# A change to a kernel

A Trainium2 kernel in Tile. Each change is traced through the code before it is run; then its result is given, and at the end why.

## The inputs

From the reference program:

~~~python
kernel_name = 'mk_conv_preact_d2_conv_nchw32_f4a4f8'
def setup_inputs(seed: int = 0):
    np.random.seed(seed)
    _w = jnp.asarray
    def _rec_inputs():
        import jax
        import jax.numpy as jnp
        _gk = jax.random.key(seed)
        x = 0.007807 + 0.1251 * jax.random.normal(jax.random.fold_in(_gk, 1), (32, 32, 128, 128), jnp.float32)
        return x
    x = _rec_inputs()
    def _L0_conv_setup():
        import jax, jax.numpy as jnp
        import numpy as np
        NUM_ITER = 5
        B_S, C, N_C = (32, 32, 128)
        key = jax.random.key(seed)
        X = jax.random.normal(key, (B_S, C, N_C, N_C), dtype=jnp.float32)
        A = jnp.einsum('bcij,bckj->bcik', X, X) / N_C
        A = A + 0.001 * jnp.eye(N_C, dtype=jnp.float32)
        return {'A': A}
    _L0_conv_all = _L0_conv_setup()
    _L0_conv_in = {k: v for k, v in _L0_conv_all.items() if k in ()}
    del _L0_conv_all
    def _L1_conv_setup():
        import jax, jax.numpy as jnp
        import numpy as np
        M1 = 32
        M2 = 32
        key = jax.random.key(seed)
        k1, k2, k3 = jax.random.split(key, 3)
        in_ch, out_ch = (32, 32)
        scale = 1.0 / (in_ch * out_ch)
        x = jax.random.normal(k1, (8, in_ch, 256, 256), dtype=jnp.float32)
        weights1 = scale * jax.random.uniform(k2, (in_ch, out_ch, M1, M2), dtype=jnp.float32)
        weights2 = scale * jax.random.uniform(k3, (in_ch, out_ch, M1, M2), dtype=jnp.float32)
        return {'x': x, 'weights1': weights1, 'weights2': weights2}
    _L1_conv_all = _L1_conv_setup()
    _L1_conv_in = {k: v for k, v in _L1_conv_all.items() if k in ('weights1', 'weights2', )}
    del _L1_conv_all
    return {
        "x": x,
        "L1_conv_weights1": _L1_conv_in["weights1"],
        "L1_conv_weights2": _L1_conv_in["weights2"],
    }
~~~

## The kernel

This version passes the check below.

~~~python
from contextlib import ExitStack
import concourse.bass as bass
import concourse.tile as tile
from concourse import mybir
from concourse.masks import make_identity
from concourse._compat import with_exitstack
F32 = mybir.dt.float32
AF = mybir.ActivationFunctionType
ALU = mybir.AluOpType
AX = mybir.AxisListType
PSUM = bass.MemoryType.PSUM
DRAM = bass.MemoryType.DRAM
P = 128
B = 32
C = 32
G = 16
LANES, LESS = 9, 5
FAR, NEAR = 27 / 9, 25 / 5
GROUPS = (20, 7, 3, 2)
QA = 3 + 12 ** (1 / 3)
QR = 2 * QA - 9
QD = 39 / QA
MS = 1 / QR
EYE = QD * MS * MS
QF = EYE / (36 / 16)
EYE_V = 3 * MS
EYE_Q = 36 / 39 * MS
QS = 16 / 39 * MS
TURNED = QS / MS
FIRST = GROUPS[0] - 1
MORE = FIRST * 8 + 6
NB = 8
EPS = 1e-5
K = 64
KK = 16
L = 32
T_FW = slice(0, 64)
T_FH = slice(64, 192)
T_IH = slice(192, 320)
T_IW = slice(320, 576)
T_COLS = 576
class InOrder:
    def __init__(self, tc):
        self.tensor, self.vector, self.scalar, self.gpsimd, self.sync = (
            Engine(tc, getattr(tc.nc, n)) for n in ("tensor", "vector", "scalar", "gpsimd", "sync")
        )
class Engine:
    def __init__(self, tc, engine):
        self.tc, self.engine = tc, engine
    def __getattr__(self, name):
        issue = getattr(self.engine, name)
        def issued(*args, **kw):
            return self.tc.keep_in_program_order(issue(*args, **kw))
        return issued
@with_exitstack
def conv_preact_kernel(
    ctx: ExitStack,
    tc: tile.TileContext,
    x: bass.AP,
    xt_in: bass.AP,
    xs_in: bass.AP,
    wk: bass.AP,
    table: bass.AP,
    out: bass.AP,
):
    nc = InOrder(tc)
    const = ctx.enter_context(tc.tile_pool(name="const", bufs=1))
    dram = ctx.enter_context(tc.tile_pool(name="dram", bufs=1, space=DRAM))
    tab = const.tile([P, T_COLS], F32, name="tab")
    nc.sync.dma_start(out=tab, in_=table)
    ident = const.tile([P, P], F32, name="ident")
    make_identity(tc.nc, ident)
    eye1 = const.tile([P, 1, P], F32, name="eye")
    nc.vector.tensor_scalar_mul(eye1[:, 0, :], ident, EYE)
    eye = eye1.to_broadcast([P, 4, P])
    eyes = []
    for n, f in (("v", EYE_V), ("q", EYE_Q), ("p", EYE_V * TURNED)):
        e = const.tile([P, 1, P], F32, name=f"eye_{n}")
        nc.vector.tensor_scalar_mul(e[:, 0, :], ident, f)
        eyes.append(e.to_broadcast([P, 4, P]))
    eye_v, eye_q, eye_p = eyes
    avg_mean = const.tile([P, P], F32, name="avg_mean")
    nc.vector.memset(avg_mean, -1.0 / 512)
    avg_v = const.tile([P, 1], F32, name="avg_v")
    nc.vector.memset(avg_v, 0.5 / (P * P))
    avg_0 = const.tile([P, 1], F32, name="avg_0")
    nc.vector.memset(avg_0, -P * P / 256)
    mid = [dram.tile([P, C, P], F32, name=f"mid{b}", tag=f"mid{b}") for b in range(B)]
    xs, od = [], []
    for i, n in enumerate(GROUPS):
        few = n <= NB
        shape = [KK // 2, P, n, 64] if few else [KK, P, B, 32]
        if i == len(GROUPS) - 1:
            od.append(dram.tile([4, KK, 16 * n, 64], F32, name=f"od{i}", tag=f"od{i}"))
            continue
        xs.append(dram.tile(shape, F32, name=f"xs{i}", tag=f"xs{i}"))
        shape = [KK, 4, 32, 8 * C] if few else [KK, 4, B, L * C]
        od.append(dram.tile(shape, F32, name=f"od{i}", tag=f"od{i}"))
    where = [(i, b) for i, n in enumerate(GROUPS) for b in range(n)]
    stp = ctx.enter_context(tc.tile_pool(name="stp", bufs=4))
    up = ctx.enter_context(tc.tile_pool(name="up", bufs=1))
    sp = ctx.enter_context(tc.tile_pool(name="sp", bufs=1))
    small = ctx.enter_context(tc.tile_pool(name="small", bufs=1))
    sets = ctx.enter_context(tc.tile_pool(name="sets", bufs=1))
    ps8 = ctx.enter_context(tc.tile_pool(name="ps8", bufs=8, space=PSUM))
    first = ExitStack()
    early = first.enter_context(tc.tile_pool(name="early", bufs=1, side="right"))
    modes = inv = None
    diags, plain = [], []
    def change():
        nonlocal modes, inv, early
        first.close()
        early = None
        modes = ctx.enter_context(tc.tile_pool(name="modes", bufs=1, side="right"))
        inv = ctx.enter_context(tc.tile_pool(name="inv", bufs=1, side="right"))
        for i in range(2):
            diags.append(modes.tile([P, 2048], F32, name=f"diag{i}"))
            plain.append(modes.tile([P, 1024], F32, name=f"plain{i}"))
    tail = False
    def page(name):
        return modes.tile([P, 1024], F32, tag="page", name=name, bufs=3)
    def bank():
        return ps8.tile([P, 4, P], F32, tag="ps", name="ps")
    def warm(n):
        ps = bank()
        for _ in range(n):
            nc.tensor.matmul(ps, ident, tab[:, 0:512], start=True, stop=True)
    def root(v, n, s):
        s0 = small.tile([P, n], F32, tag="root_0", name="root_0")
        nc.scalar.activation(s0, v, AF.Sqrt)
        yield
        q = small.tile([P, n], F32, tag="root_1", name="root_1")
        nc.vector.reciprocal(q, s0)
        nc.vector.tensor_mul(q, q, v)
        nc.vector.tensor_tensor(q, q, s0, ALU.add)
        nc.vector.tensor_scalar_mul(s, q, 0.5)
    def moments(st, ms, tag):
        n = st.shape[1]
        f = st.rearrange("p g (e t) -> p g e t", t=3)
        nc.vector.tensor_reduce(ms, f[:, :, :, 1], AX.X, ALU.add)
        yield from pause
        pm = bank()[:, 0, 0:n]
        nc.tensor.matmul(pm, avg_mean, ms, start=True, stop=True)
        nm = small.tile([P, n], F32, tag=f"{tag}_nm", name=f"{tag}_nm", bufs=2)
        nc.vector.tensor_scalar_mul(nm, pm, 2.0)
        d = small.tile([P, n, 2], F32, tag=f"{tag}_d", name=f"{tag}_d")
        nc.vector.tensor_tensor(
            d, f[:, :, :, 1], nm[:, :, None].to_broadcast([P, n, 2]), ALU.add
        )
        nc.vector.tensor_mul(d, d, d)
        nc.vector.scalar_tensor_tensor(d, d, 128.0, f[:, :, :, 2], ALU.mult, ALU.add)
        return nm, d
    pause = (None, None)
    def kept(issued):
        return issued
    def prep(bs, made):
        n = len(bs)
        nc_, ng = n * C, n * G
        first_b = bs[0]
        st = small.tile([P, ng, 6], F32, tag="a_st", name=f"a_st{first_b}", bufs=2)
        tiles = []
        parts = [(b, i) for b in bs for i in range(C // 4)]
        ahead = 3 if first_b else 8
        def load(k):
            b, i = parts[k]
            if first_b or i < 4:
                t = stp.tile([P, 2, 2 * P], F32, tag="xs", name=f"xs{b}_{i}")
            else:
                t = four("turn", True).rearrange("p (j c) x -> p j (c x)", j=2)
            src = xs_in[b, :, 2 * i : 2 * i + 2].rearrange("p g h c -> p g (h c)")
            kept(nc.scalar.dma_start(out=t, in_=src))
            tiles.append(t)
        for k in range(ahead):
            load(k)
        yield
        for k in range(len(parts)):
            for j in range(2):
                nc.vector.bn_stats(st[:, 2 * k + j, :], tiles[k][:, j, :])
            yield
            if k + ahead < len(parts):
                load(k + ahead)
        ms = small.tile([P, ng], F32, tag="a_ms", name=f"a_ms{first_b}")
        nm, d = yield from moments(st, ms, "a")
        yield from pause
        pq = bank()[:, 0, 0:nc_]
        nc.tensor.matmul(pq, avg_mean, d.rearrange("p g c -> p (g c)"), start=True, stop=True)
        if not first_b:
            warm(5)
        v = small.tile([P, nc_ + ng], F32, tag="a_v", name=f"a_v{first_b}")
        nc.vector.tensor_scalar_mul(v[:, 0:nc_], pq, -512 / (P * P))
        yield
        vg = small.tile([P, ng], F32, tag="a_vg", name=f"a_vg{first_b}")
        nc.vector.tensor_reduce(
            vg, v[:, 0:nc_].rearrange("p (g c) -> p g c", c=2), AX.X, ALU.add
        )
        nc.vector.tensor_scalar(v[:, nc_:], vg, 0.5, EPS, ALU.mult, ALU.add)
        yield
        s = small.tile([P, nc_ + ng], F32, tag="a_r_s", name=f"a_r_s{first_b}", bufs=2)
        yield from root(v, nc_ + ng, s)
        iv = small.tile([P, nc_ + ng], F32, tag="a_inv", name=f"a_inv{first_b}")
        nc.vector.reciprocal(iv, s)
        yield
        sc = small.tile([P, nc_], F32, tag="a_sc", name=f"a_sc{first_b}", bufs=2)
        nc.vector.tensor_scalar_mul(sc, iv[:, 0:nc_], MS / P)
        off = small.tile([P, ng, 2], F32, tag="a_off", name=f"a_off{first_b}", bufs=2)
        nc.vector.tensor_tensor(
            off,
            sc.rearrange("p (g c) -> p g c", c=2),
            nm[:, :, None].to_broadcast([P, ng, 2]),
            ALU.mult,
        )
        off = off.rearrange("p g c -> p (g c)")
        sn = small.tile([P, nc_], F32, tag="a_t_s", name=f"a_t_s{first_b}", bufs=3)
        for k, b in enumerate(bs):
            g, c = slice(k * G, k * G + G), slice(k * C, k * C + C)
            made[b] = (nm[:, g], sc[:, c], off[:, c], sn[:, c])
        yield
        nn = small.tile([P, ng, 2], F32, tag="a_d", name=f"a_n{first_b}")
        nc.vector.tensor_tensor(
            nn,
            s[:, 0:nc_].rearrange("p (g c) -> p g c", c=2),
            iv[:, nc_:, None].to_broadcast([P, ng, 2]),
            ALU.mult,
        )
        nn = nn.rearrange("p g c -> p (g c)")
        for far in sorted({is_far(b) for b in bs}):
            of = [k for k, b in enumerate(bs) if is_far(b) == far]
            c = slice(of[0] * C, of[-1] * C + C)
            f = EYE_Q * QS if far else EYE * QF
            nc.vector.tensor_scalar_mul(nn[:, c], nn[:, c], P * (1.5 / f) ** 2)
        yield
        yield from root(nn, nc_, sn)
        yield
    rooms = dict(b=(4, 6), xt=(10, 5), x=(3, 2), r=(4, 0), v=(3, 2), w=(3, 2), q=(4, 2))
    rooms.update(my=(4, 3), mb=(2, 4), t=(3, 2), y4=(2, 2), turn=(0, 4))
    turns = dict.fromkeys(rooms, 0)
    def four(tag, more):
        n, m = rooms[tag]
        shape = [P, 4, 2, P] if tag == "my" else [P, 4, P]
        if more:
            turns[tag] += 1
            if turns[tag] % (n + m) >= n:
                return early.tile(shape, F32, tag=tag + "_early", name=tag, bufs=m)
        return sets.tile(shape, F32, tag=tag, name=tag, bufs=n)
    def taken(ps, tag, more, f=1.0):
        t = four(tag, more)
        if f == 1.0:
            nc.scalar.copy(t, ps)
        else:
            nc.scalar.mul(t, ps, f)
        return t
    def plus(ps, f, t, tag, more):
        s = four(tag, more)
        nc.vector.scalar_tensor_tensor(s, ps, f, t, ALU.mult, ALU.add)
        return s
    def blocks(t):
        return t.rearrange("p c x -> p (c x)").rearrange("p (a c j) -> p a c j", a=4, c=4)
    def minus(eye, m, t):
        nc.gpsimd.tensor_tensor(t, eye, m, ALU.subtract)
        return t
    def products(lhsT, rhs):
        ps = bank()
        for j in range(4):
            nc.tensor.matmul(ps[:, j, :], lhsT[:, j], rhs[:, j], start=True, stop=True)
        return ps
    def transposed(t):
        ps = bank()
        for j in range(4):
            nc.tensor.transpose(ps[:, j, :], t[:, j, :], ident)
        return ps
    def is_far(b):
        return 0 < b < FIRST
    def has_more(b, g):
        return b * (C // 4) + g < MORE
    raw = {}
    def fetch(b, g):
        queue = nc.sync if is_far(b) else nc.scalar
        xt, t = four("xt", has_more(b, g)), four("b", has_more(b, g))
        kept(queue.dma_start(out=t, in_=x[b, :, 4 * g : 4 * g + 4, :]))
        kept(queue.dma_start(out=xt, in_=xt_in[b, :, 4 * g : 4 * g + 4, :]))
        raw[b, g] = xt, t
    norms = []
    def staged(b, g, nm, sc, off, sn):
        m = four("x", has_more(b, g))
        xt, mb = raw.pop((b, g))
        def on_scalar(t, x, offset, scale, c):
            c = slice(c, c + 1)
            kept(
                nc.scalar.activation(t, x, AF.Identity, bias=offset[:, c], scale=scale[:, c])
            )
        for j in range(4):
            c = 4 * g + j
            if j < 2 or not is_far(b):
                kept(
                    nc.gpsimd.tensor_scalar(
                        m[:, j, :],
                        xt[:, j, :],
                        nm[:, c // 2 : c // 2 + 1],
                        sc[:, c : c + 1],
                        ALU.add,
                        ALU.mult,
                    )
                )
            else:
                on_scalar(m[:, j, :], xt[:, j, :], off, sc, c)
            on_scalar(mb[:, j, :], mb[:, j, :], off, sc, c)
            yield
        v = minus(eye_v, mb, four("v", True)) if is_far(b) else None
        ready.append((xt, m, mb, v))
        yield
    def near_quartic(m, mb, more):
        v = plus(m, -QA * MS, products(mb, m), "v", more)
        yield
        r = four("r", more)
        nc.gpsimd.tensor_tensor(r, mb, eye, ALU.add)
        yield
        w = plus(transposed(v), 1.0, r, "w", more)
        yield from rest
        q = plus(products(v, w), QF / (16 * MS**4), eye, "q", more)
        yield from rest
        return q
    def turned(ps, more):
        t = four("turn", more)
        nc.vector.transpose(blocks(t), ps.rearrange("p c (i b) -> p b c i", b=4))
        return t
    def away(t):
        held = dram.tile([P, 512], F32, name="turn", tag="turn", bufs=12)
        kept(nc.sync.dma_start(out=held, in_=t.rearrange("p c x -> p (c x)")))
        return held
    def back(held, tag, more):
        t = four(tag, more)
        src = held.rearrange("(a i) (b x) -> (i b) a x", a=4, b=4)
        into = t.rearrange("p c x -> p (c x)").rearrange("p (a x) -> p a x", a=4)
        kept(nc.sync.dma_start(out=into, in_=src))
        return t
    def by_rows(t):
        return blocks(t).rearrange("p a c j -> p c a j")
    def far_quartic(m, mb, v, f, later, more):
        ps = products(m, mb)
        held = away(turned(ps, more))
        if later:
            yield
        nc.vector.scalar_tensor_tensor(v, ps, 1 / (9 * MS), v, ALU.mult, ALU.add)
        if not later:
            yield
        minus(eye_q, m, m)
        yield
        w = back(held, "w", more)
        yield
        yield from rest
        q = plus(products(v, by_rows(w)), 9 / (39 * MS**2 * f**2), m, "q", more)
        yield from rest
        return q
    rest = (None, None)
    def newton(g, sn, xt, m, mb, v, far, more):
        qf, et, eye_t = (QS, EYE_Q, eye_q) if far else (QF, EYE, eye)
        if far:
            q = yield from far_quartic(m, mb, v, 1.0, False, more)
        else:
            q = yield from near_quartic(m, mb, more)
        my = four("my", more)
        y = my[:, :, 0, :]
        nc.scalar.mul(y, products(q, mb if far else m), 1 / (MS * qf))
        yield from rest
        m = my[:, :, 1, :]
        ps = products(y, q) if far else products(q, y)
        if far:
            held = away(turned(ps, more))
            yield
            nc.scalar.mul(m, ps, MS / qf)
            yield
            mb = back(held, "mb", more)
            yield from rest
            yield from rest
            v = four("r", more)
            form = "p c (a j) -> p c a j"
            minus(eye_p.rearrange(form, a=4), by_rows(mb), v.rearrange(form, a=4))
            q = yield from far_quartic(m, by_rows(mb), v, TURNED, True, more)
            w, y4 = four("t", more), four("y4", more)
            nc.scalar.mul(w, products(q, by_rows(mb)), 1 / (MS * qf * TURNED))
            ps = products(q, y)
            for j in range(4):
                c = 4 * g + j
                nc.scalar.mul(y4[:, j, :], ps[:, j, :], sn[:, c : c + 1])
        else:
            nc.scalar.mul(m, ps, MS / qf)
            yield from rest
            mb = taken(transposed(m), "mb", more)
            yield from rest
            q = yield from near_quartic(m, mb, more)
            both = [bank().rearrange("p (j k) x -> p j k x", k=2) for _ in range(2)]
            for j in range(4):
                nc.tensor.matmul(both[j // 2][:, j % 2], q[:, j], my[:, j], start=True, stop=True)
            w, y4 = four("t", more), four("y4", more)
            for h in range(2):
                nc.scalar.mul(w[:, 2 * h : 2 * h + 2, :], both[h][:, :, 1, :], 1 / (MS * qf))
            for j in range(4):
                c = 4 * g + j
                nc.scalar.mul(y4[:, j, :], both[j // 2][:, j % 2, 0, :], sn[:, c : c + 1])
        yield from rest
        t = plus(products(w, q), -0.5 * et / (1.5 * qf), eye_t, "t", more)
        yield from rest
        ps = products(y4, t) if far else products(t, y4)
        nc.vector.tensor_tensor(xt, ps, xt, ALU.add)
        if not todo and lanes.count(None) == LANES - 1:
            warm(2)
        yield
    folds = {}
    settled = []
    def settle(b, g, st, xt):
        kept(nc.sync.dma_start(out=mid[b][:, 4 * g : 4 * g + 4, :], in_=xt))
        if g % 2 == 0:
            folds[b, g // 2] = sets.tile([P, 8, P], F32, tag="fold", name=f"fold{b}_{g}", bufs=3)
        f = folds[b, g // 2][:, 4 * (g % 2) : 4 * (g % 2) + 4, :]
        for half, op in enumerate((ALU.add, ALU.subtract)):
            nc.gpsimd.tensor_tensor(
                f[:, :, 64 * half : 64 * half + 64], xt[:, :, 0:64], xt[:, :, 64:128], op
            )
        for j in range(2):
            at = 8 * (g // 2 % 2) + 4 * (g // 4) + 2 * (g % 2) + j
            nc.vector.bn_stats(
                st[:, at, :], xt[:, 2 * j : 2 * j + 2, :].rearrange("p c h -> p (c h)")
            )
        settled.append(rounds)
        yield
    def forward(b, q, u):
        yield
        fs = [folds.pop((b, 2 * q + i)) for i in range(2)]
        ps = bank()
        out = ps.rearrange("p j x -> p (j x)").rearrange("p (c h) -> p c h", h=64)
        cos, sin = (slice(T_FW.start + 32 * i, T_FW.start + 32 * i + 32) for i in range(2))
        for i in (1, 0):
            rows = slice(64 * i + 32, 64 * i + 64)
            kept(
                nc.tensor.matmul(
                    out[rows, :, 1:64], tab[:, sin], fs[i][:, :, 65:128], start=True, stop=True
                )
            )
            rows = slice(64 * i, 64 * i + 32)
            kept(
                nc.tensor.matmul(out[rows], tab[:, cos], fs[i][:, :, 0:64], start=True, stop=True)
            )
        for i in (1, 0):
            rows = slice(64 * i + 32, 64 * i + 64)
            kept(
                nc.tensor.matmul(
                    out[rows, :, 0], tab[:, cos], fs[i][:, :, 64], start=True, stop=True
                )
            )
        nc.vector.transpose(
            u[:, q].rearrange("p c a l -> p (c a l)"), ps.rearrange("p j x -> p (j x)")
        )
        yield
    scales = {}
    def summed(b, st):
        mq = small.tile([P, 2, G], F32, tag="b_mq", name=f"b_mq{b}")
        _, d = yield from moments(st, mq[:, 0, :], "b")
        yield
        nc.vector.tensor_reduce(mq[:, 1, :], d, AX.X, ALU.add)
        wide = small.tile([P, 2, G, 2], F32, tag="b_wide", name=f"b_wide{b}")
        nc.vector.tensor_copy(wide, mq[:, :, :, None].to_broadcast([P, 2, G, 2]))
        wide = wide.rearrange("p k g c -> p k (g c)")
        yield from pause
        pv = bank()[:, 0, :]
        for i in range(4):
            rows = slice(C * i, C * i + C)
            nc.tensor.matmul(pv[rows, 0:1], wide[:, 1, :], avg_v, start=True, stop=True)
        nc.tensor.matmul(pv[0:C, 1:2], wide[:, 0, :], avg_0, start=True, stop=True)
        v = small.tile([P, 2], F32, tag="b_v", name=f"b_v{b}")
        nc.vector.tensor_scalar(v[:, 0:1], pv[:, 0:1], 1.0, EPS, ALU.mult, ALU.add)
        nc.vector.tensor_copy(v[0:C, 1:2], pv[0:C, 1:2])
        yield
        s = small.tile([P, 3], F32, tag="b_r", name=f"b_r{b}")
        nc.scalar.activation(s[:, 0:1], v[:, 0:1], AF.Sqrt)
        yield
        nc.vector.reciprocal(s[:, 1:2], s[:, 0:1])
        nc.vector.tensor_scalar(
            s[:, 2:3], v[:, 0:1], s[:, 1:2], s[:, 1:2], ALU.mult, ALU.mult
        )
        nc.vector.tensor_scalar(s[:, 2:3], s[:, 2:3], -0.5, 1.5, ALU.mult, ALU.add)
        r = small.tile([P, 1], F32, tag="b_inv", name=f"b_inv{b}")
        nc.vector.tensor_mul(r, s[:, 1:2], s[:, 2:3])
        scales[b] = v, r
        yield
    def spectrum(b, u):
        uv = u.rearrange("p q c a (t e l) -> p a e t (q c) l", e=2, l=4)
        ps = [bank() for _ in range(2)]
        for a in range(2):
            for i in range(2):
                for e in range(2):
                    rows = slice(64 * i, 64 * i + 64)
                    nc.tensor.matmul(
                        ps[i][64 * e : 64 * e + 64, 0:2, :],
                        tab[rows, T_FH.start + a * K : T_FH.start + (a + 1) * K],
                        uv[rows, a, e],
                        start=(a == 0),
                        stop=(a == 1),
                    )
        z = sp.tile([P, 4, P], F32, tag="sp", name="z", bufs=2)
        for i in range(2):
            nc.scalar.copy(
                z.rearrange("p t (l i c) -> p t l i c", i=2, c=G)[:, :, :, i, :],
                ps[i].rearrange("p a x -> p (a x)")[:, 0:256].rearrange(
                    "p (t c l) -> p t l c", c=G, l=4
                ),
            )
        yield
        v, r = scales.pop(b)
        ps = transposed(z)
        spec = sp.tile([P, 4, P], F32, tag="sp", name=f"spec{b}", bufs=2)
        spec = spec.rearrange("p a x -> p (a x)").rearrange("p (k q t) -> p k q t", q=4, t=8)
        nc.scalar.activation(
            spec.rearrange("p k q t -> p t (k q)"),
            ps.rearrange("p t (e k) -> p (t e) k", e=2),
            AF.Identity,
            scale=r,
        )
        yield
        nc.vector.scalar_tensor_tensor(
            spec[0:C, 0, 0, 0:1], v[0:C, 1:2], r[0:C], spec[0:C, 0, 0, 0:1], ALU.mult, ALU.add
        )
        yield
        i, j = where[b]
        if i == len(xs):
            for e, t in enumerate(diags):
                for l4 in range(4):
                    rows = slice(32 * l4, 32 * l4 + 32)
                    copy = nc.scalar.copy if l4 % 2 else nc.vector.tensor_copy
                    copy(
                        t.rearrange("p (m b l f) -> p m b l f", b=2, l=4, f=4)[rows, :, j, l4, :],
                        spec[rows, 8 * e : 8 * e + 8].rearrange("p k q (h f) -> p (k q h) f", f=4),
                    )
            if tail:
                warm(2)
            yield
            return
        kept(
            nc.sync.dma_start(
                out=xs[i][:, :, j, :].rearrange("k p m -> p k m"),
                in_=spec.rearrange("p (k e) q t -> p k (e q t)", e=KK // xs[i].shape[0]),
            )
        )
        yield
    def wide_products(i):
        n = GROUPS[i]
        wts = [t.rearrange("p (l q t o) -> p l q t o", l=4, q=4, t=4) for t in diags]
        xks = [t.rearrange("p (b m) -> p b m", b=B) for t in plain]
        def load(step):
            kk, h = divmod(step, 2)
            for l4 in range(4):
                rows = slice(32 * l4, 32 * l4 + 32)
                kept(nc.sync.dma_start(out=wts[h][rows, l4], in_=wk[kk, rows, h]))
            if not h:
                kept(nc.sync.dma_start(out=xks[kk % 2][:, 0:n, :], in_=xs[i][kk, :, 0:n, :]))
        def store(kk, om):
            kept(
                nc.sync.dma_start(
                    out=od[i][kk].rearrange("q b x -> (q b) x"),
                    in_=om,
                )
            )
        for t in diags + plain:
            nc.gpsimd.memset(t, 0.0)
        load(0)
        load(1)
        done = None
        for step in range(2 * KK):
            yield
            kk, h = divmod(step, 2)
            wt, xk = wts[h], xks[kk % 2]
            if not h:
                om = page(f"om{i}_{kk}")
            pm = bank()
            for t in range(4):
                for q in range(4):
                    nc.tensor.matmul(
                        pm[32 * q : 32 * q + 32, t, :],
                        xk[:, :, 8 * q + 4 * h + t],
                        wt[:, :, q, t, :],
                        start=True,
                        stop=True,
                    )
            nc.scalar.copy(
                om.rearrange("p (o l) -> p o l", l=L)[:, :, 16 * h : 16 * h + 16],
                pm.rearrange("p t (l o) -> p o (t l)", l=4),
            )
            if done and not h:
                store(*done)
            if h:
                done = kk, om
            if step + 2 < 2 * KK:
                load(step + 2)
        store(*done)
        yield
    def small_products(i):
        n = GROUPS[i]
        parts = [slice(32 * q, 32 * q + 4 * n) for q in range(4)] if n < NB else [slice(0, P)]
        size = 4 * n * 64
        xks = [
            t[:, size * j : size * j + size].rearrange("p (b m) -> p b m", m=64)
            for t in diags
            for j in range(2048 // size)
        ]
        wts = [t.rearrange("p (e q t o) -> p e q t o", e=2, q=4, t=4) for t in plain]
        def load_weights(kk):
            kept(nc.sync.dma_start(out=wts[kk % len(wts)], in_=wk[kk]))
        def load_spectra(k2):
            for l4 in range(4):
                rows = slice(32 * l4, 32 * l4 + 32)
                kept(
                    nc.sync.dma_start(
                        out=xks[k2 % len(xks)][rows, n * l4 : n * l4 + n, :],
                        in_=xs[i][k2, rows, 0:n, :],
                    )
                )
        def store(k2, om):
            for rows in parts:
                kept(
                    nc.sync.dma_start(
                        out=od[i][2 * k2 : 2 * k2 + 2].rearrange("e q b x -> (q b) e x")[rows],
                        in_=om.rearrange("p (e x) -> p e x", e=2)[rows],
                    )
                )
        for t in diags:
            nc.gpsimd.memset(t, 0.0)
        for kk in range(2):
            load_weights(kk)
        for k2 in range(len(xks)):
            load_spectra(k2)
        done = None
        for kk in range(KK):
            yield
            if kk % 2:
                yield
            k2, e = divmod(kk, 2)
            wt, xk = wts[kk % len(wts)], xks[k2 % len(xks)]
            if not e:
                pm = bank()
            for t in range(8):
                for q in range(4):
                    nc.tensor.matmul(
                        pm[32 * q : 32 * q + 4 * n, 2 * e + t // 4, 32 * (t % 4) : 32 * (t % 4) + 32],
                        xk[:, :, 32 * e + 8 * q + t],
                        wt[:, t // 4, q, t % 4, :],
                        start=True,
                        stop=True,
                    )
            if kk + len(wts) < KK:
                load_weights(kk + len(wts))
            if done and not e:
                store(*done)
            if e:
                om = page(f"om{i}_{k2}")[:, 0:512]
                for j, rows in enumerate(parts):
                    copy = nc.vector.tensor_copy if j % 2 else nc.scalar.copy
                    copy(om[rows], pm.rearrange("p a x -> p (a x)")[rows])
                done = k2, om
                if k2 + len(xks) < KK // 2:
                    load_spectra(k2 + len(xks))
        store(*done)
        if i == len(GROUPS) - 2:
            for t in diags:
                nc.gpsimd.memset(t, 0.0)
            for kk in range(2):
                load_weights(kk)
        yield
    def last_products(i):
        for e in range(2):
            load_input(B - GROUPS[i], e)
        for kk in range(KK):
            if kk % 4 == 0:
                yield
                om = page(f"om{i}_{kk}").rearrange("p (f s o) -> p s f o", f=4, s=8)
            if kk % 2 == 0:
                pm = bank()
            for h in range(2):
                if kk < 2:
                    wt = plain[kk][:, 512 * h : 512 * h + 512].rearrange("p (q x) -> p q x", q=4)
                else:
                    wt = late_wts[2 * kk - 4 + h]
                for q in range(4):
                    m = 8 * (kk % 8) + 2 * q + h
                    nc.tensor.matmul(
                        pm[32 * q : 32 * q + 32, 2 * (kk % 2) + h, :],
                        diags[kk // 8][:, 32 * m : 32 * m + 32],
                        wt[:, q, :],
                        start=True,
                        stop=True,
                    )
            if kk % 2:
                half = kk % 4 // 2
                copy = nc.vector.tensor_copy if half else nc.scalar.copy
                copy(
                    om[:, 4 * half : 4 * half + 4], pm.rearrange("p s (f o) -> p s f o", f=4)
                )
            if kk % 4 == 3:
                for f in range(4):
                    queue = nc.scalar if f % 2 else nc.sync
                    kept(
                        queue.dma_start(
                            out=od[i][f, kk - 3 : kk + 1].rearrange("k r x -> r k x"),
                            in_=om[f::4, :, f, :].rearrange("p (k h) o -> p k (h o)", h=2),
                        )
                    )
        warm(9)
        yield
    def weights():
        kinds = [("b", 2)] * 3 + [("x", 2), ("b", 4), ("x", 4), ("x", 10)]
        kinds += [("my", 11)] * 2 + [("r", 12)] * 3 + [("mb", 15)] * 2 + [("v", 15)] * 2
        kinds += [("w", 16)] * 2 + [("my", 16), ("r", 17), ("v", 18)] + [("q", 19)] * 3
        first = B * C // 4 - 10
        spare = []
        for half in range(4, 2 * KK):
            while not spare:
                if kinds and kinds[0][1] <= len(steps_of_last):
                    t = four(kinds.pop(0)[0], False)
                elif len(settled) > first and settled[first] < rounds - 4:
                    t = four("xt", False)
                    first += 1
                else:
                    yield
                    continue
                spare.extend([t] if len(t.shape) == 3 else [t[:, :, k, :] for k in range(2)])
            t = spare.pop(0)
            late_wts.append(t)
            kept(
                nc.sync.dma_start(
                    out=t, in_=wk[half // 2, :, half % 2].rearrange("p q t o -> p q (t o)")
                )
            )
            yield
    obs = {}
    yts = {}
    def load_products(b):
        if b < B and b not in obs:
            g, n = where[b]
            few = GROUPS[g] <= NB
            ob = page(f"or{b}") if few else inv.tile([P, 1024], F32, tag="ob", name=f"ob{b}", bufs=2)
            if g == len(GROUPS) - 1:
                pass
            elif few:
                src, dst = od[g][:, :, n : 4 * GROUPS[g] : GROUPS[g], :].rearrange("k q l x -> (k q) l x"), "p (l x) -> p l x"
            else:
                src, dst = od[g][:, :, n, :].rearrange("k q x -> (k q) x"), "p (l x) -> p (l x)"
            if g == len(GROUPS) - 1:
                src = od[g].rearrange("f k (q b l) x -> b f k q (l x)", q=4, l=4)[n]
                src, dst = src.rearrange("f k q x -> (k q) f x"), "p (l x) -> p l x"
            for e in range(2):
                kept(nc.sync.dma_start(out=ob[64 * e : 64 * e + 64].rearrange(dst, l=4), in_=src))
            obs[b] = ob
    def load_input(b, e):
        if b >= B or (b, e) in yts:
            return
        yts[b, e] = []
        for i in range(2):
            o = 16 * e + 8 * i
            turn = len(yts) + i
            if len(settled) == B * C // 4 and not folds and turn % 3 == 2:
                y = sets.tile([P, 8, P], F32, tag="fold", name=f"yt{b}_{o}", bufs=3)
            else:
                y = inv.tile([P, 8, P], F32, tag="yt", name=f"yt{b}_{o}", bufs=6)
            kept(nc.sync.dma_start(out=y, in_=mid[b][:, o : o + 8, :]))
            yts[b, e].append(y)
    stores = []
    def store():
        while stores:
            b, o, y = stores.pop(0)
            kept((nc.scalar if tail else nc.sync).dma_start(out=out[b, :, o : o + 8, :], in_=y))
    sums = []
    holding = []
    def unfold():
        while sums:
            b, o, y, d = sums.pop(0)
            engine = nc.vector if tail and o % 16 else nc.gpsimd
            for half, op in enumerate((ALU.subtract, ALU.add)):
                yh = y[:, :, 64 * half : 64 * half + 64]
                engine.tensor_tensor(yh, yh, d, op)
            stores.append((b, o, y))
    placed = {}
    def place(b):
        if GROUPS[where[b][0]] > NB:
            placed[b] = obs[b]
            return
        ob = placed[b] = inv.tile([P, 1024], F32, tag="ob", name=f"ob{b}", bufs=2)
        if where[b][0] == len(GROUPS) - 1:
            for h, copy in enumerate((nc.scalar.copy, nc.vector.tensor_copy)):
                copy(
                    ob.rearrange("p (o h f l) -> p h o f l", h=2, f=4, l=4)[:, h],
                    obs[b].rearrange("p (f l h o) -> p h o f l", f=4, l=4, h=2)[:, h],
                )
        else:
            nc.scalar.copy(
                ob.rearrange("p (o t l) -> p o t l", t=8, l=4),
                obs[b].rearrange("p (l t o) -> p o t l", l=4, t=8),
            )
    def inverse(b):
        more = where[b][1] < GROUPS[where[b][0]] - 1
        if b not in placed:
            load_products(b)
            if tail and more:
                load_products(b + 1)
            load_input(b, 0)
            yield
            place(b)
            if not tail:
                yield
        ob = placed.pop(b).rearrange("p (e j m) -> p e j m", e=2, j=4)
        if more:
            load_products(b + 1)
        pg = [bank() for _ in range(2)]
        for j in range(4):
            for e in range(2):
                rows = slice(64 * e, 64 * e + 64)
                nc.tensor.matmul(
                    pg[e][:, j, :], ob[rows, e, j, :], tab[rows, T_IH], start=True, stop=True
                )
        gts = []
        for e in range(2):
            gts.append(inv.tile([P, 4, P], F32, tag="gt", name=f"gt{b}_{e}", bufs=3))
            nc.scalar.copy(gts[e], pg[e])
        if tail and more:
            place(b + 1)
        store()
        load_input(b, 1)
        unfold()
        yield
        for e in range(2):
            store()
            py = [bank().rearrange("p j x -> p (j x)") for _ in range(4)]
            py = [p.rearrange("p (c x) -> p c x", c=4) for p in py]
            cos, sin = (slice(T_IW.start + P * i, T_IW.start + P * i + P) for i in range(2))
            for table, h in ((cos, slice(0, 65)), (sin, slice(65, 128))):
                for i in range(4):
                    rows = slice(32 * i, 32 * i + 32)
                    nc.tensor.matmul(
                        py[i][:, :, h],
                        tab[rows, table],
                        gts[e][rows, :, h],
                        start=True,
                        stop=True,
                    )
            d = page(f"d{b}_{e}").rearrange("p (c h) -> p c h", h=64)
            for i in range(2):
                for j in range(2):
                    n = 2 * (1 - i) + j
                    nc.scalar.copy(d[:, 4 * n : 4 * n + 4, :], py[n][:, :, 64:128])
                for j in range(2):
                    y = yts[b, e][i][:, 4 * j : 4 * j + 4, :]
                    y = y.rearrange("p c (s h) -> p c s h", s=2)
                    half = py[2 * i + j][:, :, None, 0:64].to_broadcast([P, 4, 2, 64])
                    nc.vector.tensor_tensor(y, half, y, ALU.add)
                unfold()
                sums.append((b, 16 * e + 8 * i, yts[b, e][i], d[:, 8 * i : 8 * i + 8, :]))
                if not i:
                    holding.append(b)
                    yield
                    holding.pop()
                    store()
            if e and more:
                load_input(b + 1, 0)
                if b + 1 not in placed:
                    place(b + 1)
            yield
        if not more:
            unfold()
            yield
            store()
    made = {}
    preps = []
    posts = []
    specs = []
    prods = []
    backs = []
    def step(queue):
        while queue and next(queue[0], queue) is queue:
            queue.pop(0)
    late_wts = []
    steps_of_last = []
    loads = []
    rounds = 0
    lanes = [None] * LANES
    due = 0
    todo = [(b, g) for b in range(B) for g in range(C // 4)]
    fetches = list(todo)
    stages = list(todo)
    ready = []
    ended = {}
    def stage():
        b, g = stages.pop(0)
        if g == 0:
            while b not in made:
                step(preps)
        while coming and (b, g) >= coming[0][0]:
            preps.append(prep(coming.pop(0)[1], made))
        norms.append(staged(b, g, *made[b]))
        if fetches:
            fetch(*fetches.pop(0))
    def end(b, g, xt):
        if g == 0:
            u = up.tile([P, 2, 8, 2, L], F32, tag="u", name=f"u{b}")
            st = small.tile([P, G, 6], F32, tag="b_st", name=f"b_st{b}", bufs=2)
            ended[b] = (u, st)
        u, st = ended[b]
        posts.append(settle(b, g, st, xt))
        if g == C // 4 - 1:
            posts.append(then(summed(b, st)))
        if g % 4 == 3:
            posts.append(forward(b, g // 4, u))
        if g == C // 4 - 1:
            posts.append(last(b, u))
    def then(following):
        specs.append(following)
        return
        yield
    def last(b, u):
        specs.append(spectrum(b, u))
        i, n = where[b]
        if n == GROUPS[i] - 1:
            specs.append(follow(i))
        return
        yield
    def follow(i):
        if i == len(GROUPS) - 1:
            prods.append(last_products(i))
        else:
            prods.append((small_products if GROUPS[i] <= NB else wide_products)(i))
        backs.append(finish(prods))
        for b in range(B):
            if where[b][0] == i:
                backs.append(inverse(b))
        yield
    def finish(queue):
        while queue:
            yield
    preps.append(prep([0], made))
    step(preps)
    coming = [((0, 0), [1])] + [((b - 2, 4 if b < FIRST else 2), [b, b + 1]) for b in range(2, B, 2)]
    fetch(*fetches.pop(0))
    stage()
    fetch(*fetches.pop(0))
    while todo or any(lanes) or posts or specs or prods or backs:
        tail = not todo and not any(lanes)
        if early and len(settled) >= MORE:
            change()
        for i in range(LANES):
            step(norms)
            step(loads)
            far = todo and is_far(todo[0][0])
            under_way = [is_far(lane[0]) for lane in lanes if lane]
            room = far or under_way.count(False) + 0.6 * under_way.count(True) < LESS
            if lanes[i] is None and todo and room and rounds >= due:
                due = max(due, rounds - 1) + (FAR if far else NEAR)
                while norms:
                    step(norms)
                b, g = todo.pop(0)
                xt = ready[0][0]
                lanes[i] = (b, g, xt, newton(g, made[b][3], *ready.pop(0), far, has_more(b, g)))
                if stages:
                    stage()
                if not todo:
                    loads.append(weights())
            if lanes[i] is not None:
                b, g, xt, steps = lanes[i]
                if (b, g) == (B - 1, C // 4 - 1):
                    steps_of_last.append(rounds)
                if next(steps, lanes) is lanes:
                    lanes[i] = None
                    end(b, g, xt)
            if i == 1 and (early or rounds % 2):
                step(preps)
            if i == 2 or tail:
                step(specs)
            if i == 3 or tail:
                step(posts)
            turn = rounds % 10 in (0, 3, 7)
            if i == 0 and not turn or tail:
                step(prods)
            if i == 0 and (turn or holding) or tail and not (posts or specs):
                step(backs)
        rounds += 1
def _order():
    import numpy as np
    return np.concatenate([np.arange(65), np.arange(127, 64, -1)])
def _table():
    import numpy as np
    k = np.concatenate([np.arange(32), np.arange(96, 128)]).reshape(4, KK).T.reshape(K)
    n = _order()
    row = 2 * np.pi * (np.outer(n, k) % P) / P
    col = 2 * np.pi * (np.outer(n, np.arange(L)) % P) / P
    t = np.zeros((P, T_COLS))
    t[:, T_FW] = np.concatenate([np.cos(col), np.sin(col)], 1)
    half = np.concatenate([np.cos(row), -np.sin(row)], 1)[0:64]
    half[0] = np.concatenate([k % 2 == 0, k % 2 == 1])
    half = half.reshape(2, 32, 2, K).transpose(2, 1, 0, 3).reshape(64, P)
    t[:, T_FH] = np.tile(half, (2, 1))
    half = np.concatenate([np.cos(row)[0:64], np.sin(row)[0:64]])
    half[0], half[64] = k % 2 == 0, -(k % 2)
    t[:, T_IH] = np.tile(half.T, (2, 1))
    t[:, T_IW] = np.tile(np.concatenate([np.cos(col).T, np.sin(col).T], 1) / (P * P), (4, 1))
    return t.astype(np.float32)
_OUT = (B, P, C, P)
def kernel(**inputs):
    import numpy as np
    import concourse.bacc as bacc
    from concourse.bass_utils import run_bass_kernel_spmd
    nc = bacc.Bacc("TRN2", target_bir_lowering=False, num_devices=1)
    order = _order()
    x = np.asarray(inputs["x"])[:, :, order][..., order]
    w = np.stack([np.asarray(inputs[f"L1_conv_weights{i}"]) for i in (1, 2)])
    w = w.reshape(2, 2, 2, 8, 2, 4, 4, 2, KK, 2, 4, 4)
    w = w.transpose(8, 11, 2, 1, 3, 9, 0, 7, 10, 4, 6, 5)
    arrays = {
        "in_x": np.ascontiguousarray(x.transpose(0, 2, 1, 3)),
        "in_xs": np.ascontiguousarray(
            x.transpose(0, 3, 1, 2).reshape(B, P, G, 2, P).transpose(0, 1, 2, 4, 3)
        ),
        "in_xt": np.ascontiguousarray(x.transpose(0, 3, 1, 2)),
        "in_wk": np.ascontiguousarray(w).reshape(KK, P, 2, 4, 4, C),
        "in_table": _table(),
    }
    aps = {
        n: nc.dram_tensor(n, a.shape, mybir.dt.from_np(a.dtype), kind="ExternalInput").ap()
        for n, a in arrays.items()
    }
    args = [aps[f"in_{n}"] for n in ("x", "xt", "xs", "wk", "table")]
    args.append(nc.dram_tensor("out", _OUT, F32, kind="ExternalOutput").ap())
    with tile.TileContext(nc) as tc:
        conv_preact_kernel(tc, *args)
    r = run_bass_kernel_spmd(nc, [arrays], core_ids=[0])
    out = np.empty((B, C, P, P), np.float32)
    out[:, :, order[:, None], order[None, :]] = r.results[0]["out"].transpose(0, 2, 3, 1)
    return out
~~~

## The check

Each version is built for the chip and then run in the instruction-level simulator with its race detector on. The run must end, and the outputs must be finite and agree with the reference within bounds. A version can fail by a data race, a semaphore race, a deadlock, NaN or inf, wrong values, a read of memory that it has not written, or a refusal by the build. The simulator fills memory that was never written with NaN and refuses most reads of bytes that still belong to an earlier tile. Tile gives a tile its slot at its first write; tiles of one tag take their slots in the order in which the code first writes them, while other ready work may be reordered; a deadlock over slots is found when the kernel is built.

## Change 1, to the kernel above

~~~diff
--- before.py
+++ after.py
@@ -667,6 +667,8 @@
     def last_products(i):
         for e in range(2):
             load_input(B - GROUPS[i], e)
+        negative.append(four("y4", False).rearrange("p c x -> p (c x)"))
+        nc.scalar.mul(negative[0][:, 0:256], tab[:, T_IW], -1.0)
         for kk in range(KK):
             if kk % 4 == 0:
                 yield
@@ -768,6 +770,7 @@
             kept((nc.scalar if tail else nc.sync).dma_start(out=out[b, :, o : o + 8, :], in_=y))
     sums = []
     holding = []
+    negative = []
     def unfold():
         while sums:
             b, o, y, d = sums.pop(0)
@@ -822,8 +825,39 @@
             place(b + 1)
         store()
         load_input(b, 1)
+        if negative and more:
+            load_input(b + 1, 0)
+            load_input(b + 1, 1)
         unfold()
         yield
+        if where[b][0] == len(GROUPS) - 1:
+            for e in range(2):
+                py = [bank().rearrange("p c (s h) -> p c s h", s=2) for _ in range(4)]
+                minus_t, plus_t = negative[0][:, 0:256], tab[:, T_IW]
+                parts = [(t, 0, s, 0, 64) for s, t in ((0, plus_t), (1, plus_t))]
+                parts += [(t, P, s, 65, 63) for s, t in ((0, minus_t), (1, plus_t))]
+                parts += [(t, 0, s, 64, 1) for s, t in ((0, minus_t), (1, plus_t))]
+                for t, at, s, h, n in parts:
+                    for i in range(4):
+                        rows = slice(32 * i, 32 * i + 32)
+                        nc.tensor.matmul(
+                            py[i][:, :, s, h % 64 : h % 64 + n],
+                            t[rows, at : at + P],
+                            gts[e][rows, :, h : h + n],
+                            start=(h == 0),
+                            stop=(h > 0),
+                        )
+                for i in range(4):
+                    y = yts[b, e][i // 2][:, 4 * (i % 2) : 4 * (i % 2) + 4, :]
+                    whole = py[i].rearrange("p c s h -> p c (s h)")
+                    nc.vector.tensor_tensor(y, whole, y, ALU.add)
+                    if i % 2:
+                        o = 16 * e + 4 * (i - 1)
+                        kept(nc.sync.dma_start(out=out[b, :, o : o + 8, :], in_=yts[b, e][i // 2]))
+                if not e:
+                    yield
+            yield
+            return
         for e in range(2):
             store()
             py = [bank().rearrange("p j x -> p (j x)") for _ in range(4)]
@@ -975,7 +1009,10 @@
             turn = rounds % 10 in (0, 3, 7)
             if i == 0 and not turn or tail:
                 step(prods)
-            if i == 0 and (turn or holding) or tail and not (posts or specs):
+            end_of_last = len(steps_of_last) >= 16 and not tail
+            if i == 0 and (turn or holding) and not end_of_last:
+                step(backs)
+            if tail and not (posts or specs or prods):
                 step(backs)
         rounds += 1
 def _order():
~~~

### Trace

1. The diff, hunk by hunk.
 - `last_products`: a tile of tag `y4` from `sets` ([P,4,P], 2 slots) is appended to `negative`; ScalarE writes columns 0:256 with minus `tab[:, T_IW]`.
 - `negative = []` is added beside `holding`.
 - `inverse`: if `negative and more`, `load_input(b+1, 0)` and `load_input(b+1, 1)` run early (tags `yt`, 6 slots, and `fold`, 3 slots).
 - `inverse`: images of the last group take a new branch: four banks per `e`, six matmul parts, a VectorE add into `yts`, a store on sync, then `return`.
 - Main loop: `backs` is held while `end_of_last`; in the tail its extra step also waits for `prods` to be empty.

2. Names. `negative` is assigned in the kernel body before the main loop, and both generators run only from that loop, so the closures resolve. `last_products` appends before its first yield. `inverse` of the last group stands behind `finish(prods)` in `backs`, so it finds `negative[0]` written. `tab[:, T_IW]` is 320:576, 256 columns; the destination is 256 wide. ScalarE reads and writes SBUF fp32, which is legal.

3. Slot of `negative[0]`. Tag `y4` has n=2 in `sets`; `four("y4", False)` goes to `sets`. Do others ask for `y4` later? `newton` does, but `last_products` is appended by `follow(3)`, which follows `spectrum` of b=31 in `specs`, after all lanes have ended for image 31. Every `y4` request precedes it. `weights()` takes tags b, xt, x, my, r, mb, v, w and q; neither `y4` nor `t` is in it. The slot is free once its old readers end, and the tile holds it to the end.

4. Matmul shapes. `rows = 32*i` for stationary `t[rows, at:at+P]`: K=32, M=128. For `minus_t` with `at = P`, columns 128:256 are minus sine; for `plus_t`, 448:576 are sine. Moving operand `gts[e][rows, :, h:h+n]` is [32,4,n]; output is `py[i][:, :, s, h%64 : h%64+n]`. For h=0, n=64: columns 0:64. For h=65, n=63: columns 1:64, moving 65:128. For h=64, n=1: column 0, moving 64:65. All are in bounds, and both operands start on partition 32i. Four row tiles i write four separate banks `py[i]`, so no two row tiles share a bank.

5. Values. The old path gives py[0:64] = cos·g[0:64], py[64] = cos·g[64], and py[65:128] = sin·g[65:128], d = py[:,64:128]. The first half becomes half + y − d, the second half + y + d. The new s=0 is cos·g[0:64] − (cos·g[64] at column 0, sin·g[65:] at columns 1:64); s=1 has plus. `minus_t` at 0 is −cos and at P is −sin. Is −cos used for h=64? Yes, `(t, 0, s, 64, 1)` with `minus_t`. The two forms agree.

6. Accumulation bits. Parts in order: s=0 h=0 start=True; s=1 h=0 start=True; then four with start=False. The Trainium skill (PSUM page) says a `first_mm` matmul clears `has_written` over the whole 2 KiB bank on the quadrants written, not only its columns. The bank is [P,4,2,64] fp32 = 2048 bytes, M=128 means all four quadrants.
 - Part 0 (s=0, start): clears all bits, overwrites the 256 words of s=0 and sets their bits.
 - Part 1 (s=1, start): clears the bits of the whole bank, s=0 included; writes s=1 and sets its bits.
 - Part 2 (s=0, h=65, start=False): the bits at s=0 columns 1:64 are clear, so it overwrites instead of adding. The word holds only −sin·g, and cos·g is lost.
 - Part 3 (s=1, h=65): bits set, it adds.
 - Part 4 (s=0, h=64, start=False): column 0 bit clear, so it overwrites with −cos·g[64].
 - Part 5: adds.

7. Could a step in between save s=0? The loop is `for t, at, s, h, n in parts: for i in range(4)`, so for each bank i, parts 0 and 1 are issued one after the other, both with `start=(h == 0)` True. TensorE matmuls complete in program order, and `InOrder` keeps the written order. Nothing sets the bits of s=0 between part 1 and part 2. The s=0 half of every output channel in images 30 and 31 therefore lacks its cosine terms over 0:64, the bulk of the inverse transform for half the columns.

8. Is the effect large enough to be seen? The lost term is the cosine part of the spectral convolution for half the columns, including the zero-frequency column, added to the input residual `mid`. The table carries 1/(P·P) and the weights have scale 1/1024. The output is the spectral term plus whatever is in `mid`. `xt` there is whitened output plus the raw input, of size about 0.13 to 1. The group-normalised spectrum has modes of size about 128, times weights of about 0.0005, summed over 32 channels: about 0.4 per mode; about 2048 modes give 0.4·45/16384 ≈ 0.001 per pixel. Against a residual whose whitened part must be counted: `sn` and the normalisation leave `y4` near matrix-root size, about 0.1 to 1. The lost term could thus be about a hundredth or less of the output. Whether bounds that the document does not print in numbers would admit it is open; the zero-frequency mode is larger, though, since `avg_0` seeds it from the mean.

9. Zero-frequency size. `mq[:,0,:]` sums half-means, and `avg_0 = -64` multiplies it over 128 partitions: the unnormalised sum is 16384·mean, scaled by r. With mean/deviation possibly 0.05, the mode is some 800, times positive weights averaging 0.0005 over 32 channels of like sign: about 13, over 16384 again about 0.001. So the lost part stays small, though systematic.

10. Other places. Input slots: with `negative`, image 30 loads 31's two halves before its own four are released: 4+4=8 tiles over `yt` (6) and `fold` (3). `turn % 3 == 2` sends a third to `fold`, so about 5 or 6 fall on `yt`. Both halves of 30 are consumed without needing 31's, except sync queue order: the stores of 30 are issued on sync after the loads of 31. If a load of 31 needs a slot held by a tile of 30 whose store stands behind it on sync, the queue would block. `load_input` for 30 makes `turn = len(yts)+i`, keys (30,0)=61, (30,1)=62, (31,0)=63, (31,1)=64: turns 61,62 / 62,63 / 63,64 / 64,65. `fold` takes 62, 62 and 65, three; `yt` takes five of six. Slots left from image 29 are freed by stores already queued before them. The load closes without a cycle.

11. Bank count. `py` takes four banks per `e`, `pg` two, of eight; each is read by VectorE or ScalarE through Tile's own waits. In the main loop, `end_of_last` only delays `backs`; in the tail `prods` empties by itself, since `step(prods)` runs whenever `tail`.

12. Forecast. The one fault found is certain on every schedule: the second start clears the bits of the first half, and four partial sums per image half are overwritten. No earlier stop is met. The result is finite and wrong in images 30 and 31; the doubt is only whether the bounds are tight enough to notice the missing cosine terms.

Verdict before the run: it gives wrong values (chance of passing: 14 in 100).

### Result

The version deadlocked.

~~~text
DeadlockException: Deadlock detected!
Tile yt30_16_37045 (needed by I-37046, InstDMACopy from kernel.py::53) is waiting for a slot of tag 'yt' of pool 'inv' (bufs=6); all of that tag's slots are held by yt27_24_36612, yt28_0_36791, yt28_16_36877, yt28_24_36879, yt28_8_36793, yt30_8_37043.
Tile om3_8_37133 (needed by I-37169, InstTensorCopy from kernel.py::53) is waiting for a slot of tag 'page' of pool 'modes' (bufs=3); all of that tag's slots are held by om3_0_37051, om3_4_37092, or29_36859.
Tile ps_37250 (needed by I-37254, InstMatmult from kernel.py::53) is waiting for a slot of tag 'ps' (without tag= or offset=, a tile's tag is its name) of pool 'ps8' (bufs=8); all of that tag's slots are held by ps_37134, ps_37152, ps_37175, ps_37193, ps_37226, ps_37227, ps_37228, ps_37229.
If the tiles on a line above must be live at the same time, raise bufs= for their tag or give some of them another tag.
  line 1064, in kernel: with tile.TileContext(nc) as tc:
~~~

## Trying a fix

Line 1 of the message has `yt30_16` waiting while `yt27_24`, four `yt28` tiles and `yt30_8` fill the six slots. `end_of_last` and the new `prods` condition in the tail hold `inverse(28)`, likely at its first yield. Then `last_products` issues `load_input(30, e)`: `yt30_0` goes to `fold`, `yt30_8` takes the last slot, and `yt30_16` blocks sync. The `out` stores that free slots come later, once `prods` is empty. Lines 2 and 3 follow, since the `om3_0` stores stand behind that load. The new tail condition set it off. Releases that precede the loads in program order would avoid it. Dropping the early loads keeps the new schedule, and `inverse(30)` loads both halves itself. Step 6's slip is mended too: one opening matmul covers both halves.

~~~diff
--- before.py
+++ after.py
@@ -666,6 +666,4 @@
         yield
     def last_products(i):
-        for e in range(2):
-            load_input(B - GROUPS[i], e)
         negative.append(four("y4", False).rearrange("p c x -> p (c x)"))
         nc.scalar.mul(negative[0][:, 0:256], tab[:, T_IW], -1.0)
@@ -835,7 +833,7 @@
                 py = [bank().rearrange("p c (s h) -> p c s h", s=2) for _ in range(4)]
                 minus_t, plus_t = negative[0][:, 0:256], tab[:, T_IW]
-                parts = [(t, 0, s, 0, 64) for s, t in ((0, plus_t), (1, plus_t))]
-                parts += [(t, P, s, 65, 63) for s, t in ((0, minus_t), (1, plus_t))]
-                parts += [(t, 0, s, 64, 1) for s, t in ((0, minus_t), (1, plus_t))]
+                parts = [(plus_t, 0, slice(0, 2), 0, 64)]
+                parts += [(t, P, slice(s, s + 1), 65, 63) for s, t in ((0, minus_t), (1, plus_t))]
+                parts += [(t, 0, slice(s, s + 1), 64, 1) for s, t in ((0, minus_t), (1, plus_t))]
                 for t, at, s, h, n in parts:
                     for i in range(4):
@@ -844,5 +842,7 @@
                             py[i][:, :, s, h % 64 : h % 64 + n],
                             t[rows, at : at + P],
-                            gts[e][rows, :, h : h + n],
+                            gts[e][rows, :, None, h : h + n].to_broadcast(
+                                [32, 4, s.stop - s.start, n]
+                            ),
                             start=(h == 0),
                             stop=(h > 0),
~~~

`last_products` then asks for no `yt` slot, and its pages turn over in the two slots beside `or29`. Image 29 loads behind the stores of 27 and 28. Images 30 and 31 together need five `yt` and three `fold` tiles, within six and three. The opening matmul fills all 512 columns, so every later part adds onto set bits. The remaining risk is the repeated moving operand, which the build may refuse, or a slot cycle elsewhere in the tail. Chance of passing: 82 in 100.

The patched version stopped with an error in the simulator.

~~~text
RuntimeError: I-37404: start=False matmul into ps_37392 outside an open accumulation group in that PSUM bank (none started, already stopped, or the data belongs to another group): missing start=True?
~~~

### A second try, on top of the first

The run shows that the deadlock is gone and that another fault, hidden by it, now stops the simulator. `I-37404` is a `start=False` matmul into `ps_37392` with no open group in its bank. The line `stop=(h > 0)` gives `stop=True` to all four parts after the opening one. Four banks and then four matmuls per part fit the numbers: if `ps_37392` is `py[0]`, the opening part begins at 37396, the s=0, h=65 part at 37400, and the s=1, h=65 part at 37404. So the second part likely closed the group and the third met it closed. The flag came with the change's own branch. The repair here leaves the group open until the bank's last matmul, which is the h=64 part on the second half. Only that part then carries the stop, in each of the four banks.

~~~diff
--- before.py
+++ after.py
@@ -846,5 +846,5 @@
                             ),
                             start=(h == 0),
-                            stop=(h > 0),
+                            stop=(h == 64 and s.start == 1),
                         )
                 for i in range(4):
~~~

Each bank now has one start, over all its columns, three parts that neither start nor stop, and one final stop before VectorE reads it. The second part had already been accepted inside the open group, so the third to fifth should be too. The last matmul writes only one column per channel. A check that follows stops by column rather than by bank could still object to the read, which is less likely given the message's wording. Chance of passing: 88 in 100.

The patched version passed the check.

The run confirms that the patched version builds and agrees with the reference; it was not run on a chip. The patch cures the slot cycle and the second start; no run tested either hunk alone, nor whether wrong values followed from step 6. It gives up loading image 30 before the last products. The added `or prods` is likely another place to mend. "Image 29 loads behind the stores of 27 and 28" is false: `load_input(b + 1, 0)` is traced before the last two stores of image 28.

## Why change 1 failed

The deciding rule for the deadlock is program order per engine with fixed slots; it comes from the code and the message. Where the kernel keeps the written order on each engine, as `InOrder` does here, a load that waits for a slot holds back everything later on its queue, and here the release was traced later still. In the tail `store()` issues on `nc.scalar`, so the cycle closes through a second queue: the release stands behind ScalarE's copy into `om3_8`, whose page waits for stores of `om3_0` that stand behind the load on sync. Before the change, `not (posts or specs)` let `backs` step while `prods` was unfinished, so releases were traced between blocks of products.

The second run adds a rule of the simulator for matmuls like the ones here: a `start=False` matmul needs an open accumulation group in its bank, and a `stop=True` on part of the bank's columns closes it for the other columns too. The Trainium skill (PSUM page) says that on the chip `last_mm` has no observable effect, so that stop was an objection of the check alone, and the second try only quiets it. The start is different: by the same page it clears bits over the whole bank on the quadrants written, so after a second start there the next `start=False` matmul onto an earlier partial sum overwrites it instead of adding.

On a chip the deadlock has no counterpart to observe, since the build stops while it orders the instructions and no program exists.

On a chip. The build stops while the instructions are being ordered, so no program exists and nothing reaches a chip.

The trace in hindsight. Step 11 went wrong: "in the tail `prods` empties by itself". It counted generator steps and never asked which slots `last_products` needs while `backs` stands still.

Step 10 never placed the first loads of image 30: it passed over `load_input(B - GROUPS[i], e)`, printed in the kernel. Its key count assumed that image 29 was loaded. In the failing version 28 was the last loaded, so `len(yts)` is 58 before, `(30,0)` gives turns 59 and 60, and `(30,1)` gives 60 and 61: one tile goes to `fold` and three want `yt`. Its "stores already queued before them" was false there, since the deferred `store()` had not been traced. In the patched version image 29 does load first, and the step's count of five `yt` and three `fold` tiles holds.

Step 6 names a second fault that the Trainium skill (PSUM page) supports. No run isolated it. The patched version lacks it, since one `start=True` matmul writes both halves of each bank. No step tested `stop=(h > 0)`, which the run of the first try refused; with the deadlock gone, the failing version would likely have met a refusal in the simulator before any wrong value. Steps 8 and 9 are rough estimates that settle nothing, and both misread `avg_0`: its factor of -64 makes the seed -16384·mean, which `spectrum` adds to the zero-frequency mode, so it takes the mean away and gives no ground for a mode of some 800. Step 12's "No earlier stop is met" was false, and so was its finite result: the build stopped first.

To carry over. When a change makes one generator wait for another to finish, list the slots each holds at that point and what the running one still loads, and check that no release stands, on its in-order queue, behind an instruction that waits, directly or through other queues, for that slot. Where matmuls accumulate, check the start and the stop flag of each, bank by bank.
